# A change to a kernel

A Trainium2 kernel in Tile for eight cores. Each change is traced through the code before it is run; then its result is given, and at the end why.

## The inputs

From the reference program:

~~~python
kernel_name = 'mk_xattn_ffn_d1_seqx_r8_167d5c'
~~~

The reference program's inputs, by name, type and shape, before any split over the cores:

~~~text
x: bfloat16 [32, 128, 128]
ctx_1024: bfloat16 [32, 128, 128]
L0_xattn_Wq: bfloat16 [128, 128]
L0_xattn_bq: bfloat16 [128]
L0_xattn_Wk: bfloat16 [128, 128]
L0_xattn_bk: bfloat16 [128]
L0_xattn_Wv: bfloat16 [128, 128]
L0_xattn_bv: bfloat16 [128]
L0_xattn_Wo: bfloat16 [128, 128]
L0_xattn_bo: bfloat16 [128]
L0_ffn_w_g: bfloat16 [8, 128]
L0_ffn_c_fc: bfloat16 [8, 128, 512]
L0_ffn_c_proj: bfloat16 [8, 512, 128]
~~~

## The kernel

This version passes the check below.

~~~python
import concourse.bass as bass
import concourse.tile as tile
from concourse import mybir
from concourse.masks import make_identity, make_upper_triangular
F32 = mybir.dt.float32
I32 = mybir.dt.int32
BF = mybir.dt.bfloat16
H = mybir.dt.float16
ALU = mybir.AluOpType
ACTF = mybir.ActivationFunctionType
AX = mybir.AxisListType
ET = mybir.EngineType
NB = 4
E = 8
CAP = 1280.0
GROUPS = [list(range(8))]
RSQ8 = 8.0 ** -0.5
DEN_MAX = 1e30
NR = 5
ORDER = """
jk:3:3 st:0 jk:3:1 tc:0:0 jk:3:2 wkm tce:0:A pw:0 st:1 km:0:1 km:1:2 ap:0
pw:1 vm:0:3 kme:0:V tx:0:0 kme:1:A txe:0:V ve:0:A tc:1:1 ap:1 qm:0:2 xb jk:0:2
R qe:0:A tx:1:0 tce:1:V jk:3:2 txe:1:V sx:1:0:0 ones sx:0:0:1 upper km:3:3 km:2:2
qm:1:1 kme:3:V vm:1:0 pm0 perm sx:1:1:0 kme:2:V wgt:3 wge qe:1:V sx:0:1:1 ve:1:V
jk:3:3 ltri sx:3:1:0 av:1:2 jk:0:2 nr:1 sx:2:0:1 sel av:0:3 ct:1:1 jk:0:1 nr:0
sx:2:1:0 jk:2:2 cte:1 ct:0:0 wo:1:2 sx:3:0:1 cte:0 xe:1 wo:0:3 jk:1:2 xe:0 av:2:1
s2:0 jk:3:3 nr:2 av:3:0 pw2:0 jk:3:2 nr:3 ct:2:2 jk:3:3 x1h:0 a2:0 ct:3:3
jk:1:2 cte:3 t2:0:1 cte:2 wo:3:0 fl t2e:0:A wo:2:3 xe:2 lgm:0:2 ur:2:0 xe:3
s2:1 flm:1 ur:1:1 jk:0:4 rt:0 pw2:1 ur:3:0 sq:2:V x1h:1 jk:2:2 a2:1 ur:7:1
fle sq:1:V t2:1:3 jk:2:2 ur:6:0 t2e:1:V sq:3:V lgm:1:0 jk:2:2 rt:1 ur:8:1 jk:2:2
sq:7:V ur:12:0 IF:2 jk:2:3 sq:8:V lr:1 cm:3 dw:2:0 lre cme d1 dw:3
sq:12:V cc sq:6:P ex ur:4:1 d2 ur:11:0 dw:12:1 gr dw:8:3 sq:4:P ur:9:1
dw:6:2 sc:1 dw:7 sq:11:V ur:0:0 sq:9:V ur:14:1 dw:4:0 sc:3 dw:9 sq:0:V ai:1:2
ur:5:0 sc:4 ur:13:1 sq:14:V dw:0:3 dw:1 sq:5:V ac:4 ur:10:0 sc:0 dw:5 sq:13:V
ai:0:3 ac:0 sc:2 ac:1 dw:13 sq:10:V ur:15:1 sc:6 dw:10:0 ac:2 dw:11 ac:3
sq:15:V dw:14:1 em:0 sc:5 dw:15 ac:5 sc:7 ac:6 jk:3:2 ac:7 em:1
"""
def input_shard_spec():
    ax = ("core_a", "core_b", "hbm")
    return {"x": (ax, None, None), "ctx_1024": (ax, None, None)}
def kernel(tc, ins, outs):
    nc = tc.nc
    V, S, G, T = nc.vector, nc.scalar, nc.gpsimd, nc.tensor
    out = outs[0][:]
    ins = {k: v[:] for k, v in ins.items()}
    from contextlib import ExitStack
    with ExitStack() as es:
        es.enter_context(tc.manual_schedule(engines={ET.PE, ET.Activation, ET.DVE, ET.Pool}))
        cst = es.enter_context(tc.tile_pool(name="cst", bufs=1))
        wk = es.enter_context(tc.tile_pool(name="wk", bufs=2))
        ffp = es.enter_context(tc.tile_pool(name="ffp", bufs=3))
        ps = es.enter_context(tc.tile_pool(name="ps", bufs=1, space=bass.MemoryType.PSUM))
        def bank(k, dt=F32):
            return ps.tile([128, 512 if dt == F32 else 1024], dt, tag=f"b{k}", bufs=1, name=f"b{k}")
        def big(k):
            return ps.tile([128, 1024], F32, tag=f"big{k}", bufs=1, name=f"big{k}")
        def act_copy(o, i):
            S.activation(out=o, in_=i, func=ACTF.Copy)
        def dve_copy(o, i):
            V.tensor_copy(out=o, in_=i)
        copy = {"A": act_copy, "V": dve_copy}
        x = cst.tile([128, NB, 128], BF, name="x")
        ctx = cst.tile([128, NB, 128], BF, name="ctx")
        xr = ins["x"].rearrange("b p c -> p b c")
        cr = ins["ctx_1024"].rearrange("b p c -> p b c")
        wts, bia = {}, {}
        def ldw(n, eng):
            t = cst.tile([128, 128], BF, name="w" + n)
            eng.dma_start(out=t[:], in_=ins["L0_xattn_" + n])
            wts[n] = t
        def ldb(n, eng):
            t = cst.tile([128, 1], BF, name="b" + n)
            eng.dma_start(out=t[:], in_=ins["L0_xattn_" + n].rearrange("(p o) -> p o", o=1))
            bia[n] = t
        nc.sync.dma_start(out=x[:, 0:2, :], in_=xr[:, 0:2, :])
        nc.scalar.dma_start(out=ctx[:, 0:2, :], in_=cr[:, 0:2, :])
        ldw("Wk", nc.sync)
        ldw("Wq", nc.scalar)
        nc.sync.dma_start(out=x[:, 2:4, :], in_=xr[:, 2:4, :])
        nc.sync.dma_start(out=ctx[:, 2:4, :], in_=cr[:, 2:4, :])
        ldb("bq", nc.scalar)
        ldw("Wv", nc.sync)
        ldb("bv", nc.sync)
        ldw("Wo", nc.sync)
        bo = cst.tile([128, 128], BF, name="bo")
        nc.sync.dma_start(out=bo[:], in_=ins["L0_xattn_bo"].partition_broadcast(128))
        wg = cst.tile([8, 128], BF, name="wg")
        nc.sync.dma_start(out=wg[:], in_=ins["L0_ffn_w_g"])
        wfc = cst.tile([128, E, 512], BF, name="wfc")
        wpj = cst.tile([128, E, 4, 128], BF, name="wpj")
        for e0 in (0, 4):
            nc.sync.dma_start(out=wfc[:, e0:e0 + 4, :], in_=ins["L0_ffn_c_fc"][e0:e0 + 4].rearrange("e c f -> c e f"))
            nc.sync.dma_start(
                out=wpj[:, e0:e0 + 4, :, :],
                in_=ins["L0_ffn_c_proj"][e0:e0 + 4].rearrange("e (p j) c -> p e j c", j=4),
            )
        jkt = cst.tile([128, 512], BF, name="jkt")
        V.memset(jkt[:], 0.5)
        identb = cst.tile([128, 128], BF, name="identb")
        make_identity(nc, identb[:])
        mh = cst.tile([128, 2], F32, name="mh")
        G.memset(mh[:], -0.5)
        cmask = cst.tile([128, 4, 4, 4, 8], BF, name="cmask")
        V.memset(cmask[:], 0.0)
        for m in range(4):
            V.memset(cmask[:, m, :, m, :], 1.0)
        ident = cst.tile([128, 128], H, name="ident")
        V.tensor_copy(out=ident[:], in_=identb[:])
        vaug = cst.tile([128, NB, 16, 9], BF, name="vaug")
        G.memset(vaug[:], 1.0)
        def flat(ap):
            return ap.rearrange("p b t -> p (b t)")
        hs = [slice(0, 2), slice(2, 4)]
        def persistent(name, shape, dt):
            return cst.tile([128] + shape, dt, name=name)
        ctxT = persistent("ctxT", [NB, 128], BF)
        xn = persistent("xn", [NB, 128], H)
        xnT = persistent("xnT", [NB, 128], H)
        Km = persistent("Km", [NB, 4, 128], H)
        QT = persistent("QT", [NB, 128], H)
        Wkm = persistent("Wkm", [4, 128], BF)
        xb = persistent("xb", [NB, 128], F32)
        x1 = persistent("x1", [NB, 128], F32)
        x1h = persistent("x1h", [NB, 128], H)
        xn2 = persistent("xn2", [NB, 128], H)
        xn2T = persistent("xn2T", [NB, 128], H)
        lg = persistent("lg", [NB, E], F32)
        t8 = persistent("t8", [NB, E], F32)
        ria = persistent("ria", [NB, 16], F32)
        ones = persistent("ones", [128], H)
        ut = persistent("ut", [128], H)
        us = persistent("us", [128], H)
        sel = persistent("sel", [4, 128], H)
        R = persistent("R", [32], F32)
        wgT = persistent("wgT", [8], H)
        perm = persistent("perm", [2, 2, 128], H)
        ltc = persistent("ltc", [8, 8], F32)
        lt = persistent("lt", [8], F32)
        pm = persistent("pm", [16, 2, 8], F32)
        oh = persistent("oh", [NB, 2, E], H)
        w = persistent("w", [NB, E], F32)
        ohf = [oh[:, t].rearrange("p k e -> p (k e)") for t in range(NB)]
        ec = persistent("ec", [8, 16], F32)
        rk = persistent("rk", [NB, 16], F32)
        wo = persistent("wo", [NB, 2, E], F32)
        dd = persistent("dd", [NB], F32)
        ex = persistent("ex", [NB], F32)
        pp = persistent("pp", [NB, 2], F32)
        cnt = persistent("cnt", [16], F32)
        every = [persistent(f"every{h}", [8, 256], BF) for h in range(2)]
        outv = out.rearrange("b s c -> (b s) c").rearrange("(r h p i) c -> h p r (i c)", r=8, h=2, i=2)
        t_ = {}
        def ln_stats(src, key):
            mv = cst.tile([128, 2, 2], F32, name=key + "mv")
            sts = []
            for i in range(2):
                st = cst.tile([128, 6], F32, name=f"{key}st{i}")
                V.bn_stats(out=st[:], in_=src[:, i, :])
                sts.append(st)
            for i in range(2):
                V.bn_aggr(out=mv[:, i, :], in_=sts[i][:])
            rs = cst.tile([128, 2], F32, name=key + "rs")
            V.tensor_scalar_add(out=rs[:], in0=mv[:, :, 1], scalar1=1e-5)
            t_[key] = (mv, rs)
        def ln_pow(key):
            G.tensor_tensor(out=t_[key][1][:], in0=t_[key][1][:], in1=mh[:], op=ALU.pow)
        def ln_apply(src, dst, key):
            mv, rs = t_[key]
            for i in range(2):
                V.tensor_scalar(out=dst[:, i, :], in0=src[:, i, :], scalar1=mv[:, i, 0:1], scalar2=rs[:, i:i + 1],
                                op0=ALU.subtract, op1=ALU.mult)
        def transposes(key, k, src, dt):
            t_[key] = pt = bank(k, dt)
            for i in range(2):
                T.transpose(out=pt[:, i * 128:(i + 1) * 128], in_=src[:, i, :], identity=(identb if dt == BF else ident)[:])
        def wkm():
            V.tensor_tensor(out=Wkm[:], in0=wts["Wk"][:].unsqueeze(1).to_broadcast([128, 4, 128]),
                            in1=cmask[:].rearrange("p m j n d -> p m (j n d)"), op=ALU.mult)
        def km(b, k):
            t_[f"km{b}"] = pk = bank(k)
            for m in range(4):
                T.matmul(out=pk[:, m * 128:(m + 1) * 128], lhsT=Wkm[:, m, :], rhs=ctxT[:, b, :], start=True, stop=True)
        def qm(h, k):
            t_[f"qm{h}"] = pq = bank(k)
            T.matmul(out=pq[:, 0:256], lhsT=wts["Wq"][:], rhs=flat(xnT[:, hs[h], :]), start=True, stop=True)
        def qe(h, e):
            pq = t_[f"qm{h}"]
            if e == "A":
                S.activation(out=flat(QT[:, hs[h], :]), in_=pq[:, 0:256], func=ACTF.Identity, bias=bia["bq"][:])
            else:
                V.tensor_scalar(out=flat(QT[:, hs[h], :]), in0=pq[:, 0:256], scalar1=bia["bq"][:], scalar2=None, op0=ALU.add)
        def vm(h, k):
            t_[f"vm{h}"] = pv = bank(k)
            for i in range(2):
                T.matmul(out=pv[:, i * 128:(i + 1) * 128], lhsT=ctxT[:, 2 * h + i, :], rhs=wts["Wv"][:], start=True, stop=True)
        def ve(h, e):
            copy[e](vaug[:, hs[h], :, 0:8], t_[f"vm{h}"][:, 0:256].rearrange("p (b h d) -> p b h d", b=2, h=16))
        def sx(b, jp, k):
            if f"E{b}" not in t_:
                t_[f"E{b}"] = wk.tile([128, 16, 128], BF, name="Et", bufs=3)
            s = big(k)
            for m in range(4):
                for j in (2 * jp, 2 * jp + 1):
                    r = slice(32 * j, 32 * j + 32)
                    T.matmul(out=s[:, (j % 2) * 512 + m * 128:(j % 2) * 512 + m * 128 + 128], lhsT=Km[r, b, m, :],
                             rhs=QT[r, b, :], start=True, stop=True)
            S.activation(out=t_[f"E{b}"][:, 8 * jp:8 * jp + 8, :], in_=s[:].rearrange("p (h q) -> p h q", h=8),
                         func=ACTF.Exp, scale=RSQ8)
        def heads(a):
            return a[:, 0:144].rearrange("p (h d) -> p h d", h=16)
        def av(b, k):
            t_[f"av{b}"] = a = bank(k)
            for h in range(16):
                T.matmul(out=heads(a)[:, h, :], lhsT=t_[f"E{b}"][:, h, :], rhs=vaug[:, b, h, :], start=True, stop=True)
        def normalise(a, ri, cn):
            V.reciprocal(out=ri, in_=heads(a)[:, :, 8])
            V.tensor_tensor(out=cn.rearrange("p (h d) -> p h d", h=16), in0=heads(a)[:, :, 0:8],
                            in1=ri.unsqueeze(2).to_broadcast([128, 16, 8]), op=ALU.mult)
        def nr(b):
            t_[f"cn{b}"] = cn = wk.tile([128, 128], H, name="cn")
            normalise(t_[f"av{b}"], ria[:, b, :], cn[:])
        def ct(b, k):
            t_[f"ct{b}"] = p = bank(k, H)
            T.transpose(out=p[:, 0:128], in_=t_[f"cn{b}"][:], identity=ident[:])
        def cte(b):
            t_[f"cT{b}"] = cT = wk.tile([128, 128], H, name="cT")
            V.tensor_scalar(out=cT[:], in0=t_[f"ct{b}"][:, 0:128], scalar1=bia["bv"][:], scalar2=None, op0=ALU.add)
        def wom(b, k):
            t_[f"wo{b}"] = po = bank(k)
            T.matmul(out=po[:, 0:128], lhsT=t_[f"cT{b}"][:], rhs=wts["Wo"][:], start=True, stop=True)
        def xe(b):
            V.tensor_tensor(out=x1[:, b, :], in0=t_[f"wo{b}"][:, 0:128], in1=xb[:, b, :], op=ALU.add)
        def lgm(h, k):
            t_[f"lg{h}"] = pl = bank(k)
            tv = flat(xn2T[:, hs[h], :]).rearrange("p (t i) -> p i t", i=2)
            for i in range(2):
                T.matmul(out=pl[:, i * 8:i * 8 + 8], lhsT=tv[:, i, :], rhs=wgT[:], start=True, stop=True)
        def rt(h):
            bs = hs[h]
            V.tensor_copy(out=lg[:, bs, :].rearrange("p b e -> p (b e)"), in_=t_[f"lg{h}"][:, 0:16])
            for i in range(2):
                V.max(out=t8[:, 2 * h + i, :], in_=lg[:, 2 * h + i, :])
            V.tensor_tensor(out=oh[:, bs, 0, :], in0=lg[:, bs, :], in1=t8[:, bs, 0:1].to_broadcast([128, 2, E]), op=ALU.is_equal)
            ge = wk.tile([128, 2, E], H, name="ge")
            V.tensor_tensor(out=ge[:], in0=lg[:, bs, :], in1=t8[:, bs, 1:2].to_broadcast([128, 2, E]), op=ALU.is_ge)
            V.tensor_tensor(out=oh[:, bs, 1, :], in0=ge[:], in1=oh[:, bs, 0, :], op=ALU.subtract)
        def fl():
            dn = wk.tile([128, NB, 16], F32, name="dn")
            V.reciprocal(out=dn[:], in_=ria[:])
            V.tensor_tensor(out=dn[:], in0=dn[:], in1=ria[:], op=ALU.max)
            mx = wk.tile([128, 1], F32, name="mx")
            V.tensor_reduce(out=mx[:], in_=dn[:], axis=AX.XY, op=ALU.max)
            t_["fl"] = f = wk.tile([128, 1], H, name="fl")
            V.tensor_scalar(out=f[:], in0=mx[:], scalar1=DEN_MAX, scalar2=None, op0=ALU.is_gt)
        def flm(k):
            t_["flp"] = pf = bank(k)
            T.matmul(out=pf[:, 0:1], lhsT=ones[:], rhs=t_["fl"][:], start=True, stop=True)
        def fle():
            t_["fi"] = fi = wk.tile([128, 1], I32, name="fi")
            V.tensor_copy(out=fi[:], in_=t_["flp"][:, 0:1])
        def cm(k):
            t_["cm"] = pc = bank(k)
            for t in range(NB):
                T.matmul(out=pc[:, 0:16], lhsT=ones[:], rhs=ohf[t], start=(t == 0), stop=(t == NB - 1))
        def cme():
            V.tensor_copy(out=cnt[:], in_=t_["cm"][:, 0:16])
        def cc():
            with tc.collective(replica_groups=GROUPS, shared_outs=[ec[:]], sems=1) as c:
                (recv,) = c.sems
                inc = c.remote_dma_broadcast_einops(ec[:], cnt[:], remote_sem=recv, repeat="R p f -> S p R f")
                c.wait_inc(recv, inc, acquire=[ec[:]])
        def lr(k):
            t_["lr"] = pr = bank(k)
            for hb in range(2):
                for i in range(2):
                    o = pr[:, (2 * hb + i) * 16:(2 * hb + i) * 16 + 16]
                    mats = [(ones, t) for t in range(2 * hb)] + [(ut, 2 * hb), (ut if i else us, 2 * hb + 1)]
                    for n, (l, t) in enumerate(mats):
                        T.matmul(out=o, lhsT=l[:], rhs=ohf[t], start=(n == 0), stop=(n == len(mats) - 1))
        def lre():
            V.tensor_copy(out=rk[:].rearrange("p b k -> p (b k)"), in_=t_["lr"][:, 0:64])
        def d1():
            V.tensor_tensor(out=dd[:], in0=t8[:, :, 1], in1=t8[:, :, 0], op=ALU.subtract)
        def exq():
            S.activation(out=ex[:], in_=dd[:], func=ACTF.Exp)
        def d2():
            V.tensor_scalar(out=dd[:], in0=ex[:], scalar1=1.0, scalar2=None, op0=ALU.add)
            V.reciprocal(out=pp[:, :, 0], in_=dd[:])
            V.tensor_tensor(out=pp[:, :, 1], in0=ex[:], in1=pp[:, :, 0], op=ALU.mult)
            V.tensor_tensor(out=wo[:], in0=oh[:], in1=pp[:].unsqueeze(3).to_broadcast([128, NB, 2, E]), op=ALU.mult)
        def gr():
            V.tensor_tensor(out=pm[:, :, 0, :], in0=ec[:].rearrange("p r k -> p k r"),
                            in1=lt[:].unsqueeze(1).to_broadcast([128, 16, 8]), op=ALU.mult)
            V.tensor_copy(out=pm[:, 8:16, 1, :], in_=ec[:, :, 0:8].rearrange("p r k -> p k r"))
            off = wk.tile([128, 16], F32, name="off")
            V.tensor_reduce(out=off[:], in_=pm[:], axis=AX.XY, op=ALU.add)
            V.tensor_tensor(out=rk[:], in0=rk[:], in1=off[:].unsqueeze(1).to_broadcast([128, NB, 16]), op=ALU.add)
            V.scalar_tensor_tensor(out=rk[:], in0=rk[:], scalar=CAP, in1=wo[:].rearrange("p b k e -> p b (k e)"),
                                   op0=ALU.is_le, op1=ALU.mult)
            V.tensor_tensor(out=w[:], in0=rk[:, :, 0:8], in1=rk[:, :, 8:16], op=ALU.add)
        A, rs_, yds, scs, accs = {}, {}, {}, {}, {}
        ups, sqs = [], []
        def ur(u, k):
            hb, e = divmod(u, 8)
            h = big(k)
            for j in range(4):
                T.matmul(out=h[:, j * 256:(j + 1) * 256], lhsT=wfc[:, e, j::4], rhs=flat(xn2T[:, hs[hb], :]),
                         start=True, stop=True)
            rs_[u] = r = ffp.tile([128, 1024], BF, name=f"r{u % NR}", bufs=1)
            ups.append(u)
            S.activation(out=r[:], in_=h[:], func=ACTF.Relu)
        def sq(u, e):
            A[u] = a = cst.tile([128, 4, 256], BF, name=f"A{u}")
            sqs.append(u)
            {"V": V, "P": G}[e].tensor_tensor(out=a[:].rearrange("p j t -> p (j t)"), in0=rs_[u][:], in1=rs_[u][:], op=ALU.mult)
        def dw(u, k=None):
            hb, e = divmod(u, 8)
            if u % 2 == 0:
                yds[u // 2] = bank(k)
            yd = yds[u // 2]
            for i in range(2):
                c0 = ((e % 2) * 2 + i) * 128
                for j in range(4):
                    T.matmul(out=yd[:, c0:c0 + 128], lhsT=A[u][:, j, i::2], rhs=wpj[:, e, j, :], start=(j == 0), stop=(j == 3))
        def sc(p):
            hb, q = divmod(p, 4)
            scs[p] = s = ffp.tile([128, 2, 2, 128], BF, name="sc")
            V.tensor_tensor(out=s[:], in0=yds[p][:].rearrange("p (e b c) -> p e b c", e=2, b=2),
                            in1=w[:, hs[hb], 2 * q:2 * q + 2].rearrange("p b e -> p e b").unsqueeze(3).to_broadcast([128, 2, 2, 128]),
                            op=ALU.mult)
        def ai(hb, k):
            accs[hb] = acc = bank(k)
            for i in range(2):
                for bb in range(2):
                    T.matmul(out=acc[:, i * 128:(i + 1) * 128], lhsT=perm[:, i, bb, :], rhs=x1h[:, 2 * hb + bb, :],
                             start=(i == 0 and bb == 0), stop=False, skip_group_check=True)
        def ac(p):
            for z in range(2):
                T.matmul(out=accs[p // 4][:, 0:256], lhsT=identb[:], rhs=scs[p][:, z].rearrange("p b c -> p (b c)"),
                         start=False, stop=(p % 4 == 3 and z == 1), skip_group_check=True)
        def em(hb):
            mine = cst.tile([128, 256], BF, name=f"mine{hb}")
            S.activation(out=mine[:], in_=accs[hb][:, 0:256], func=ACTF.Copy)
            with tc.collective(replica_groups=GROUPS, shared_outs=[every[hb][:]], sems=1) as c:
                (recv,) = c.sems
                inc = c.remote_dma_broadcast_einops(every[hb][:], mine[:], remote_sem=recv, repeat="R p f -> S p R f")
                c.wait_inc(recv, inc, acquire=[every[hb][:]])
            nc.sync.dma_start(out=outv[hb], in_=every[hb][:])
        def slow(k):
            Et = wk.tile([128, 16, 128], BF, name="EtS", bufs=1)
            NM = wk.tile([128, 4, 32], H, name="NM", bufs=1)
            mT = wk.tile([128, 128], H, name="mT", bufs=1)
            ri = wk.tile([128, 16], F32, name="riS", bufs=1)
            cn = wk.tile([128, 128], H, name="cnS", bufs=1)
            cT = wk.tile([128, 128], H, name="cTS", bufs=1)
            Qs = wk.tile([128, 128], H, name="Qs", bufs=1)
            Ks = wk.tile([128, 4, 128], H, name="Ks", bufs=1)
            Vs = wk.tile([128, 16, 9], BF, name="Vs", bufs=1)
            with tc.For_i(0, NB, 1) as b:
                one = bass.ds(b, 1)
                V.tensor_copy(out=Qs[:], in_=QT[:, one, :].rearrange("p o q -> p (o q)"))
                V.tensor_copy(out=Ks[:].rearrange("p m k -> p (m k)"), in_=Km[:, one, :, :].rearrange("p o m k -> p (o m k)"))
                V.tensor_copy(out=Vs[:].rearrange("p h d -> p (h d)"), in_=vaug[:, one, :, :].rearrange("p o h d -> p (o h d)"))
                V.memset(NM[:], 0.0)
                for j in range(4):
                    s = bank(k)
                    r = slice(32 * j, 32 * j + 32)
                    T.matmul(out=s[:], lhsT=Qs[r, :], rhs=Ks[r, :, :].rearrange("p m k -> p (m k)"), start=True, stop=True)
                    V.tensor_reduce(out=NM[:, j, 0:4], in_=s[:].rearrange("p (m k) -> p m k", m=4), axis=AX.X, op=ALU.max,
                                    negate=True)
                mt = bank(k, H)
                T.transpose(out=mt[:, 0:128], in_=NM[:].rearrange("p j m -> p (j m)"), identity=ident[:])
                V.tensor_copy(out=mT[:], in_=mt[:, 0:128])
                for j in range(4):
                    s = bank(k)
                    r = slice(32 * j, 32 * j + 32)
                    for m in range(4):
                        o = s[:, m * 128:m * 128 + 128]
                        T.matmul(out=o, lhsT=Ks[r, m, :], rhs=Qs[r, :], start=True, stop=False)
                        T.matmul(out=o, lhsT=sel[r, m, :], rhs=mT[r, :], start=False, stop=True)
                    S.activation(out=Et[:, 4 * j:4 * j + 4, :], in_=s[:].rearrange("p (h q) -> p h q", h=4), func=ACTF.Exp,
                                 scale=RSQ8)
                a = bank(k)
                for h in range(16):
                    T.matmul(out=heads(a)[:, h, :], lhsT=Et[:, h, :], rhs=Vs[:, h, :], start=True, stop=True)
                normalise(a, ri[:], cn[:])
                c = bank(k, H)
                T.transpose(out=c[:, 0:128], in_=cn[:], identity=ident[:])
                V.tensor_scalar(out=cT[:], in0=c[:, 0:128], scalar1=bia["bv"][:], scalar2=None, op0=ALU.add)
                po = bank(k)
                T.matmul(out=po[:, 0:128], lhsT=cT[:], rhs=wts["Wo"][:], start=True, stop=True)
                V.tensor_tensor(out=x1[:, one, :].rearrange("p o c -> p (o c)"), in0=po[:, 0:128], in1=xb[:, one, :].rearrange("p o c -> p (o c)"), op=ALU.add)
            for h in range(2):
                ln_stats(x1[:, hs[h], :], f"S{h}")
                ln_pow(f"S{h}")
                V.tensor_copy(out=x1h[:, hs[h], :], in_=x1[:, hs[h], :])
                ln_apply(x1[:, hs[h], :], xn2[:, hs[h], :], f"S{h}")
                transposes("St", k, xn2[:, hs[h], :], H)
                V.tensor_copy(out=flat(xn2T[:, hs[h], :]), in_=t_["St"][:, 0:256])
                lgm(h, k)
                rt(h)
            rS = wk.tile([128, 1024], BF, name="rS", bufs=1)
            for u in ups:
                hb, e = divmod(u, 8)
                r = rS if u in sqs else rs_[u]
                for j2 in range(2):
                    h = bank(k)
                    for j in range(2):
                        T.matmul(out=h[:, j * 256:(j + 1) * 256], lhsT=wfc[:, e, 2 * j2 + j::4], rhs=flat(xn2T[:, hs[hb], :]),
                                 start=True, stop=True)
                    S.activation(out=r[:, j2 * 512:(j2 + 1) * 512], in_=h[:], func=ACTF.Relu)
                if u in sqs:
                    V.tensor_tensor(out=A[u][:].rearrange("p j t -> p (j t)"), in0=r[:], in1=r[:], op=ALU.mult)
        def fallback(k):
            val = nc.values_load(t_["fi"][0:1, 0:1], engines=(ET.PE, ET.DVE, ET.Activation, ET.Pool, ET.SP), min_val=0, max_val=128,
                                 skip_runtime_bounds_check_because="a count of at most 128 partitions, only compared")
            with tc.If(val > 0):
                slow(k)
        def t2e(h, e):
            copy[e](flat(xn2T[:, hs[h], :]), t_[f"t2{h}"][:, 0:256])
        def upper():
            make_upper_triangular(nc, ut[:], val=1.0, diag=True)
            make_upper_triangular(nc, us[:], val=1.0, diag=False)
        def permc():
            G.memset(perm[:], 0.0)
            for i in range(2):
                for bb in range(2):
                    G.affine_select(out=perm[:, i, bb, :], in_=perm[:, i, bb, :], pattern=[[-2, 128]],
                                    compare_op=ALU.not_equal, fill=1.0, base=128 * bb - i, channel_multiplier=1)
        def ltri():
            G.memset(ltc[:], 1.0)
            G.affine_select(out=ltc[:], in_=ltc[:], pattern=[[1, 8], [-1, 8]], compare_op=ALU.is_gt, fill=0.0, base=0,
                            channel_multiplier=0)
            pid = nc.gpsimd.partition_id()
            G.tensor_copy(out=lt[:], in_=ltc[:, bass.ds(pid, 1), :].rearrange("p o r -> p (o r)"))
        def wgt(k):
            t_["wgt"] = p = bank(k, BF)
            T.transpose(out=p[:, 0:8], in_=wg[:], identity=identb[0:8, 0:8])
        def keep_warm(k, n):
            p = bank(k)
            for _ in range(n):
                T.matmul(out=p[:, 0:256], lhsT=jkt[:, 0:128], rhs=jkt[:, 0:256], start=True, stop=True)
        tasks = {
            "jk": keep_warm,
            "st": lambda h: ln_stats(x[:, hs[h], :], f"L{h}"),
            "pw": lambda h: ln_pow(f"L{h}"),
            "ap": lambda h: ln_apply(x[:, hs[h], :], xn[:, hs[h], :], f"L{h}"),
            "tc": lambda h, k: transposes(f"tc{h}", k, ctx[:, hs[h], :], BF),
            "tce": lambda h, e: copy[e](flat(ctxT[:, hs[h], :]), t_[f"tc{h}"][:, 0:256]),
            "wkm": wkm, "km": km,
            "kme": lambda b, e: copy[e](Km[:, b].rearrange("p m k -> p (m k)"), t_[f"km{b}"][:]),
            "tx": lambda h, k: transposes(f"tx{h}", k, xn[:, hs[h], :], H),
            "txe": lambda h, e: copy[e](flat(xnT[:, hs[h], :]), t_[f"tx{h}"][:, 0:256]),
            "qm": qm, "qe": qe, "vm": vm, "ve": ve, "sx": sx, "av": av, "nr": nr, "ct": ct, "cte": cte, "wo": wom, "xe": xe,
            "s2": lambda h: ln_stats(x1[:, hs[h], :], f"M{h}"),
            "pw2": lambda h: ln_pow(f"M{h}"),
            "x1h": lambda h: G.tensor_copy(out=x1h[:, hs[h], :], in_=x1[:, hs[h], :]),
            "a2": lambda h: ln_apply(x1[:, hs[h], :], xn2[:, hs[h], :], f"M{h}"),
            "t2": lambda h, k: transposes(f"t2{h}", k, xn2[:, hs[h], :], H),
            "t2e": t2e, "lgm": lgm, "rt": rt, "fl": fl, "flm": flm, "fle": fle, "IF": fallback,
            "cm": cm, "cme": cme, "cc": cc, "lr": lr, "lre": lre, "d1": d1, "ex": exq, "d2": d2, "gr": gr,
            "ur": ur, "sq": sq, "dw": dw, "sc": sc, "ai": ai, "ac": ac, "em": em,
            "xb": lambda: G.tensor_tensor(out=xb[:], in0=x[:], in1=bo[:].unsqueeze(1).to_broadcast([128, NB, 128]), op=ALU.add),
            "ones": lambda: G.memset(ones[:], 1.0),
            "upper": upper, "perm": permc, "ltri": ltri,
            "R": lambda: V.tensor_reduce(out=R[:], in_=identb[:].rearrange("p (j m) -> p m j", j=4), axis=AX.X, op=ALU.add),
            "sel": lambda: G.tensor_copy(out=sel[:], in_=R[:, 0:4].unsqueeze(2).to_broadcast([128, 4, 128])),
            "pm0": lambda: G.memset(pm[:], 0.0),
            "wgt": wgt,
            "wge": lambda: V.tensor_copy(out=wgT[:], in_=t_["wgt"][:, 0:8]),
        }
        for item in ORDER.split():
            name, *args = item.split(":")
            tasks[name](*[int(a) if a.isdigit() else a for a in args])
~~~

## The check

Each version is built for the chip and then run in the instruction-level simulator with its race detector on. The run must end, and the outputs must be finite and agree with the reference within bounds. A version can fail by a data race, a semaphore race, a deadlock, NaN or inf, wrong values, a read of memory that it has not written, or a refusal by the build. The simulator fills memory that was never written with NaN and refuses most reads of bytes that still belong to an earlier tile. Tile gives a tile its slot at its first write; tiles of one tag take their slots in the order in which the code first writes them, while other ready work may be reordered; a deadlock over slots is found when the kernel is built.

## Change 1, to the kernel above

~~~diff
--- before.py
+++ after.py
@@ -18,22 +18,22 @@
 DEN_MAX = 1e30
 NR = 5
 ORDER = """
-jk:3:3 st:0 jk:3:1 tc:0:0 jk:3:2 wkm tce:0:A pw:0 st:1 km:0:1 km:1:2 ap:0
-pw:1 vm:0:3 kme:0:V tx:0:0 kme:1:A txe:0:V ve:0:A tc:1:1 ap:1 qm:0:2 xb jk:0:2
-R qe:0:A tx:1:0 tce:1:V jk:3:2 txe:1:V sx:1:0:0 ones sx:0:0:1 upper km:3:3 km:2:2
-qm:1:1 kme:3:V vm:1:0 pm0 perm sx:1:1:0 kme:2:V wgt:3 wge qe:1:V sx:0:1:1 ve:1:V
-jk:3:3 ltri sx:3:1:0 av:1:2 jk:0:2 nr:1 sx:2:0:1 sel av:0:3 ct:1:1 jk:0:1 nr:0
-sx:2:1:0 jk:2:2 cte:1 ct:0:0 wo:1:2 sx:3:0:1 cte:0 xe:1 wo:0:3 jk:1:2 xe:0 av:2:1
-s2:0 jk:3:3 nr:2 av:3:0 pw2:0 jk:3:2 nr:3 ct:2:2 jk:3:3 x1h:0 a2:0 ct:3:3
-jk:1:2 cte:3 t2:0:1 cte:2 wo:3:0 fl t2e:0:A wo:2:3 xe:2 lgm:0:2 ur:2:0 xe:3
-s2:1 flm:1 ur:1:1 jk:0:4 rt:0 pw2:1 ur:3:0 sq:2:V x1h:1 jk:2:2 a2:1 ur:7:1
-fle sq:1:V t2:1:3 jk:2:2 ur:6:0 t2e:1:V sq:3:V lgm:1:0 jk:2:2 rt:1 ur:8:1 jk:2:2
-sq:7:V ur:12:0 IF:2 jk:2:3 sq:8:V lr:1 cm:3 dw:2:0 lre cme d1 dw:3
-sq:12:V cc sq:6:P ex ur:4:1 d2 ur:11:0 dw:12:1 gr dw:8:3 sq:4:P ur:9:1
-dw:6:2 sc:1 dw:7 sq:11:V ur:0:0 sq:9:V ur:14:1 dw:4:0 sc:3 dw:9 sq:0:V ai:1:2
-ur:5:0 sc:4 ur:13:1 sq:14:V dw:0:3 dw:1 sq:5:V ac:4 ur:10:0 sc:0 dw:5 sq:13:V
-ai:0:3 ac:0 sc:2 ac:1 dw:13 sq:10:V ur:15:1 sc:6 dw:10:0 ac:2 dw:11 ac:3
-sq:15:V dw:14:1 em:0 sc:5 dw:15 ac:5 sc:7 ac:6 jk:3:2 ac:7 em:1
+jk:3:1 jk:3:3 jk:3:2 st:0 jk:3:1 tc:0:0 wkm jk:3:3 pw:0 tce:0:A st:1 jk:3:1
+km:1:1 vm:0:2 ap:0 km:0:3 kme:1:A pw:1 ve:0:A tx:0:0 tc:1:1 kme:0:A txe:0:V tce:1:V
+qm:0:2 xb ap:1 km:2:0 qe:0:A km:3:3 R vm:1:1 kme:2:V sx:1:0:0 ones sx:1:1:1
+upper kme:3:V tx:1:2 wgt:0 ve:1:V pm0 jk:3:4 txe:1:V wge ltri sx:0:1:0 qm:1:3
+jk:0:3 qe:1:V sx:0:0:1 av:1:1 sel jk:3:3 nr:1 sx:3:1:0 jk:3:2 ct:1:2 jk:3:2 sx:2:1:1
+cte:1 av:0:0 jk:2:1 nr:0 sx:3:0:0 jk:2:2 ct:0:3 jk:2:1 sx:2:0:1 cte:0 wo:0:1 jk:3:3
+xe:0 av:3:2 s2:0 jk:3:3 x1h:0 av:2:0 jk:1:1 nr:3 t2:0:3 pw2:0 jk:1:1 t2e:0:V
+ct:3:1 nr:2 lgm:0:2 ur:3:0 cte:3 fl ct:2:3 ur:0:1 cte:2 flm:0 rt:0 wo:1:1
+ur:1:0 xe:1 fle s2:1 x1h:1 ur:4:1 sq:0:V ur:5:0 pw2:1 t2:1:3 sq:3:V ur:2:1
+t2e:1:V sq:4:V lgm:1:2 ur:8:0 rt:1 ur:9:1 sq:2:V IF:1 jk:1:1 lr:0 d1 cm:3
+dw:4:2 lre cme dw:0:0 cc ex ur:7:0 sq:8:V sq:5:P ur:13:1 d2 dw:8:3
+dw:2:1 gr sq:1:P ur:6:0 dw:3 ur:10:1 sq:13:V dw:5 sc:1 sq:6:P ur:11:0 sc:2
+dw:1 sq:10:V ai:0:1 ur:15:1 sc:0 dw:10:2 sq:7:P sq:11:V ur:12:0 sq:9:V dw:6:0 sq:15:V
+ur:14:1 dw:9 sq:12:V ac:0 dw:11 sc:4 dw:7 sq:14:P sc:5 dw:12:3 sc:3 dw:13
+ai:1:2 ac:4 sc:6 ac:5 dw:14:0 dw:15 ac:6 ac:1 sc:7 ac:2 ac:3 ac:7
+em:0 em:1
 """
 def input_shard_spec():
     ax = ("core_a", "core_b", "hbm")
@@ -61,7 +61,7 @@
         copy = {"A": act_copy, "V": dve_copy}
         x = cst.tile([128, NB, 128], BF, name="x")
         ctx = cst.tile([128, NB, 128], BF, name="ctx")
-        xr = ins["x"].rearrange("b p c -> p b c")
+        xr = ins["x"].rearrange("b s c -> (b s) c").rearrange("(h p i) c -> p h i c", h=2, i=2)
         cr = ins["ctx_1024"].rearrange("b p c -> p b c")
         wts, bia = {}, {}
         def ldw(n, eng):
@@ -72,11 +72,11 @@
             t = cst.tile([128, 1], BF, name="b" + n)
             eng.dma_start(out=t[:], in_=ins["L0_xattn_" + n].rearrange("(p o) -> p o", o=1))
             bia[n] = t
-        nc.sync.dma_start(out=x[:, 0:2, :], in_=xr[:, 0:2, :])
+        nc.sync.dma_start(out=x[:, 0:2, :], in_=xr[:, 0, :, :])
         nc.scalar.dma_start(out=ctx[:, 0:2, :], in_=cr[:, 0:2, :])
         ldw("Wk", nc.sync)
         ldw("Wq", nc.scalar)
-        nc.sync.dma_start(out=x[:, 2:4, :], in_=xr[:, 2:4, :])
+        nc.sync.dma_start(out=x[:, 2:4, :], in_=xr[:, 1, :, :])
         nc.sync.dma_start(out=ctx[:, 2:4, :], in_=cr[:, 2:4, :])
         ldb("bq", nc.scalar)
         ldw("Wv", nc.sync)
@@ -126,6 +126,8 @@
         xn2T = persistent("xn2T", [NB, 128], H)
         lg = persistent("lg", [NB, E], F32)
         t8 = persistent("t8", [NB, E], F32)
+        cT = persistent("cT", [2, 2, 2, 64], H)
+        rs2 = persistent("rs2", [NB], F32)
         ria = persistent("ria", [NB, 16], F32)
         ones = persistent("ones", [128], H)
         ut = persistent("ut", [128], H)
@@ -133,7 +135,6 @@
         sel = persistent("sel", [4, 128], H)
         R = persistent("R", [32], F32)
         wgT = persistent("wgT", [8], H)
-        perm = persistent("perm", [2, 2, 128], H)
         ltc = persistent("ltc", [8, 8], F32)
         lt = persistent("lt", [8], F32)
         pm = persistent("pm", [16, 2, 8], F32)
@@ -164,6 +165,19 @@
             t_[key] = (mv, rs)
         def ln_pow(key):
             G.tensor_tensor(out=t_[key][1][:], in0=t_[key][1][:], in1=mh[:], op=ALU.pow)
+        def ln2_centre(h):
+            mv = cst.tile([128, 2, 2], F32, name=f"M{h}mv")
+            for i in range(2):
+                st = wk.tile([128, 6], F32, name=f"M{i}st")
+                V.bn_stats(out=st[:], in_=x1[:, 2 * h + i, :])
+                V.bn_aggr(out=mv[:, i, :], in_=st[:])
+            for i in range(2):
+                V.tensor_scalar(out=xn2[:, 2 * h + i, :], in0=x1[:, 2 * h + i, :], scalar1=mv[:, i, 0:1], scalar2=None,
+                                op0=ALU.subtract)
+            t_[f"M{h}"] = mv
+        def ln2_pow(h):
+            G.tensor_scalar(out=rs2[:, hs[h]], in0=t_[f"M{h}"][:, :, 1], scalar1=1e-5, scalar2=None, op0=ALU.add)
+            G.tensor_tensor(out=rs2[:, hs[h]], in0=rs2[:, hs[h]], in1=mh[:], op=ALU.pow)
         def ln_apply(src, dst, key):
             mv, rs = t_[key]
             for i in range(2):
@@ -184,11 +198,12 @@
             t_[f"qm{h}"] = pq = bank(k)
             T.matmul(out=pq[:, 0:256], lhsT=wts["Wq"][:], rhs=flat(xnT[:, hs[h], :]), start=True, stop=True)
         def qe(h, e):
-            pq = t_[f"qm{h}"]
+            o = QT[:, hs[h], :].rearrange("p b (i q) -> p i b q", i=2)
+            i = t_[f"qm{h}"][:, 0:256].rearrange("p (i b q) -> p i b q", i=2, b=2)
             if e == "A":
-                S.activation(out=flat(QT[:, hs[h], :]), in_=pq[:, 0:256], func=ACTF.Identity, bias=bia["bq"][:])
+                S.activation(out=o, in_=i, func=ACTF.Identity, bias=bia["bq"][:])
             else:
-                V.tensor_scalar(out=flat(QT[:, hs[h], :]), in0=pq[:, 0:256], scalar1=bia["bq"][:], scalar2=None, op0=ALU.add)
+                V.tensor_scalar(out=o, in0=i, scalar1=bia["bq"][:], scalar2=None, op0=ALU.add)
         def vm(h, k):
             t_[f"vm{h}"] = pv = bank(k)
             for i in range(2):
@@ -223,18 +238,19 @@
             t_[f"ct{b}"] = p = bank(k, H)
             T.transpose(out=p[:, 0:128], in_=t_[f"cn{b}"][:], identity=ident[:])
         def cte(b):
-            t_[f"cT{b}"] = cT = wk.tile([128, 128], H, name="cT")
-            V.tensor_scalar(out=cT[:], in0=t_[f"ct{b}"][:, 0:128], scalar1=bia["bv"][:], scalar2=None, op0=ALU.add)
-        def wom(b, k):
-            t_[f"wo{b}"] = po = bank(k)
-            T.matmul(out=po[:, 0:128], lhsT=t_[f"cT{b}"][:], rhs=wts["Wo"][:], start=True, stop=True)
-        def xe(b):
-            V.tensor_tensor(out=x1[:, b, :], in0=t_[f"wo{b}"][:, 0:128], in1=xb[:, b, :], op=ALU.add)
+            V.tensor_scalar(out=cT[:, b // 2, :, b % 2, :], in0=t_[f"ct{b}"][:, 0:128].rearrange("p (i q) -> p i q", i=2),
+                            scalar1=bia["bv"][:], scalar2=None, op0=ALU.add)
+        def wom(h, k):
+            t_[f"wo{h}"] = po = bank(k)
+            for i in range(2):
+                T.matmul(out=po[:, i * 128:(i + 1) * 128], lhsT=cT[:, h, i].rearrange("p b q -> p (b q)"), rhs=wts["Wo"][:],
+                         start=True, stop=True)
+        def xe(h):
+            V.tensor_tensor(out=flat(x1[:, hs[h], :]), in0=t_[f"wo{h}"][:, 0:256], in1=flat(xb[:, hs[h], :]), op=ALU.add)
         def lgm(h, k):
             t_[f"lg{h}"] = pl = bank(k)
-            tv = flat(xn2T[:, hs[h], :]).rearrange("p (t i) -> p i t", i=2)
-            for i in range(2):
-                T.matmul(out=pl[:, i * 8:i * 8 + 8], lhsT=tv[:, i, :], rhs=wgT[:], start=True, stop=True)
+            for i in range(2):
+                T.matmul(out=pl[:, i * 8:i * 8 + 8], lhsT=xn2T[:, 2 * h + i, :], rhs=wgT[:], start=True, stop=True)
         def rt(h):
             bs = hs[h]
             V.tensor_copy(out=lg[:, bs, :].rearrange("p b e -> p (b e)"), in_=t_[f"lg{h}"][:, 0:16])
@@ -281,11 +297,14 @@
             V.tensor_copy(out=rk[:].rearrange("p b k -> p (b k)"), in_=t_["lr"][:, 0:64])
         def d1():
             V.tensor_tensor(out=dd[:], in0=t8[:, :, 1], in1=t8[:, :, 0], op=ALU.subtract)
+            V.tensor_tensor(out=dd[:], in0=dd[:], in1=rs2[:], op=ALU.mult)
         def exq():
             S.activation(out=ex[:], in_=dd[:], func=ACTF.Exp)
         def d2():
             V.tensor_scalar(out=dd[:], in0=ex[:], scalar1=1.0, scalar2=None, op0=ALU.add)
-            V.reciprocal(out=pp[:, :, 0], in_=dd[:])
+            V.tensor_tensor(out=rs2[:], in0=rs2[:], in1=rs2[:], op=ALU.mult)
+            V.reciprocal(out=dd[:], in_=dd[:])
+            V.tensor_tensor(out=pp[:, :, 0], in0=dd[:], in1=rs2[:], op=ALU.mult)
             V.tensor_tensor(out=pp[:, :, 1], in0=ex[:], in1=pp[:, :, 0], op=ALU.mult)
             V.tensor_tensor(out=wo[:], in0=oh[:], in1=pp[:].unsqueeze(3).to_broadcast([128, NB, 2, E]), op=ALU.mult)
         def gr():
@@ -321,7 +340,7 @@
             for i in range(2):
                 c0 = ((e % 2) * 2 + i) * 128
                 for j in range(4):
-                    T.matmul(out=yd[:, c0:c0 + 128], lhsT=A[u][:, j, i::2], rhs=wpj[:, e, j, :], start=(j == 0), stop=(j == 3))
+                    T.matmul(out=yd[:, c0:c0 + 128], lhsT=A[u][:, j, i * 128:(i + 1) * 128], rhs=wpj[:, e, j, :], start=(j == 0), stop=(j == 3))
         def sc(p):
             hb, q = divmod(p, 4)
             scs[p] = s = ffp.tile([128, 2, 2, 128], BF, name="sc")
@@ -330,10 +349,7 @@
                             op=ALU.mult)
         def ai(hb, k):
             accs[hb] = acc = bank(k)
-            for i in range(2):
-                for bb in range(2):
-                    T.matmul(out=acc[:, i * 128:(i + 1) * 128], lhsT=perm[:, i, bb, :], rhs=x1h[:, 2 * hb + bb, :],
-                             start=(i == 0 and bb == 0), stop=False, skip_group_check=True)
+            T.matmul(out=acc[:, 0:256], lhsT=ident[:], rhs=flat(x1h[:, hs[hb], :]), start=True, stop=False, skip_group_check=True)
         def ac(p):
             for z in range(2):
                 T.matmul(out=accs[p // 4][:, 0:256], lhsT=identb[:], rhs=scs[p][:, z].rearrange("p b c -> p (b c)"),
@@ -352,7 +368,7 @@
             mT = wk.tile([128, 128], H, name="mT", bufs=1)
             ri = wk.tile([128, 16], F32, name="riS", bufs=1)
             cn = wk.tile([128, 128], H, name="cnS", bufs=1)
-            cT = wk.tile([128, 128], H, name="cTS", bufs=1)
+            cTs = wk.tile([128, NB, 128], H, name="cTs", bufs=1)
             Qs = wk.tile([128, 128], H, name="Qs", bufs=1)
             Ks = wk.tile([128, 4, 128], H, name="Ks", bufs=1)
             Vs = wk.tile([128, 16, 9], BF, name="Vs", bufs=1)
@@ -386,15 +402,15 @@
                 normalise(a, ri[:], cn[:])
                 c = bank(k, H)
                 T.transpose(out=c[:, 0:128], in_=cn[:], identity=ident[:])
-                V.tensor_scalar(out=cT[:], in0=c[:, 0:128], scalar1=bia["bv"][:], scalar2=None, op0=ALU.add)
-                po = bank(k)
-                T.matmul(out=po[:, 0:128], lhsT=cT[:], rhs=wts["Wo"][:], start=True, stop=True)
-                V.tensor_tensor(out=x1[:, one, :].rearrange("p o c -> p (o c)"), in0=po[:, 0:128], in1=xb[:, one, :].rearrange("p o c -> p (o c)"), op=ALU.add)
+                V.tensor_scalar(out=cTs[:, one, :].rearrange("p o q -> p (o q)"), in0=c[:, 0:128], scalar1=bia["bv"][:],
+                                scalar2=None, op0=ALU.add)
             for h in range(2):
-                ln_stats(x1[:, hs[h], :], f"S{h}")
-                ln_pow(f"S{h}")
+                V.tensor_copy(out=cT[:, h], in_=cTs[:, hs[h], :].rearrange("p b (i q) -> p i b q", i=2))
+                wom(h, k)
+                xe(h)
+                ln2_centre(h)
+                ln2_pow(h)
                 V.tensor_copy(out=x1h[:, hs[h], :], in_=x1[:, hs[h], :])
-                ln_apply(x1[:, hs[h], :], xn2[:, hs[h], :], f"S{h}")
                 transposes("St", k, xn2[:, hs[h], :], H)
                 V.tensor_copy(out=flat(xn2T[:, hs[h], :]), in_=t_["St"][:, 0:256])
                 lgm(h, k)
@@ -421,12 +437,6 @@
         def upper():
             make_upper_triangular(nc, ut[:], val=1.0, diag=True)
             make_upper_triangular(nc, us[:], val=1.0, diag=False)
-        def permc():
-            G.memset(perm[:], 0.0)
-            for i in range(2):
-                for bb in range(2):
-                    G.affine_select(out=perm[:, i, bb, :], in_=perm[:, i, bb, :], pattern=[[-2, 128]],
-                                    compare_op=ALU.not_equal, fill=1.0, base=128 * bb - i, channel_multiplier=1)
         def ltri():
             G.memset(ltc[:], 1.0)
             G.affine_select(out=ltc[:], in_=ltc[:], pattern=[[1, 8], [-1, 8]], compare_op=ALU.is_gt, fill=0.0, base=0,
@@ -452,17 +462,15 @@
             "tx": lambda h, k: transposes(f"tx{h}", k, xn[:, hs[h], :], H),
             "txe": lambda h, e: copy[e](flat(xnT[:, hs[h], :]), t_[f"tx{h}"][:, 0:256]),
             "qm": qm, "qe": qe, "vm": vm, "ve": ve, "sx": sx, "av": av, "nr": nr, "ct": ct, "cte": cte, "wo": wom, "xe": xe,
-            "s2": lambda h: ln_stats(x1[:, hs[h], :], f"M{h}"),
-            "pw2": lambda h: ln_pow(f"M{h}"),
+            "s2": ln2_centre, "pw2": ln2_pow,
             "x1h": lambda h: G.tensor_copy(out=x1h[:, hs[h], :], in_=x1[:, hs[h], :]),
-            "a2": lambda h: ln_apply(x1[:, hs[h], :], xn2[:, hs[h], :], f"M{h}"),
             "t2": lambda h, k: transposes(f"t2{h}", k, xn2[:, hs[h], :], H),
             "t2e": t2e, "lgm": lgm, "rt": rt, "fl": fl, "flm": flm, "fle": fle, "IF": fallback,
             "cm": cm, "cme": cme, "cc": cc, "lr": lr, "lre": lre, "d1": d1, "ex": exq, "d2": d2, "gr": gr,
             "ur": ur, "sq": sq, "dw": dw, "sc": sc, "ai": ai, "ac": ac, "em": em,
             "xb": lambda: G.tensor_tensor(out=xb[:], in0=x[:], in1=bo[:].unsqueeze(1).to_broadcast([128, NB, 128]), op=ALU.add),
             "ones": lambda: G.memset(ones[:], 1.0),
-            "upper": upper, "perm": permc, "ltri": ltri,
+            "upper": upper, "ltri": ltri,
             "R": lambda: V.tensor_reduce(out=R[:], in_=identb[:].rearrange("p (j m) -> p m j", j=4), axis=AX.X, op=ALU.add),
             "sel": lambda: G.tensor_copy(out=sel[:], in_=R[:, 0:4].unsqueeze(2).to_broadcast([128, 4, 128])),
             "pm0": lambda: G.memset(pm[:], 0.0),
~~~

### Trace

1. The diff, hunk by hunk.
- ORDER: new schedule; `a2` and `perm` gone; `wo`/`xe` per half; all bank numbers changed.
- `xr` and the two x loads: token h·256+2p+i goes to `x[p, 2h+i]`.
- New persistents `cT` [2,2,2,64] and `rs2` [4]; `perm`, `permc` removed.
- `ln2_centre`/`ln2_pow`: `xn2` is only centred; `rs2` holds rstd; new wk tags `M0st`, `M1st`.
- `qe`, `cte`: 4-D permuting access patterns; `wom`/`xe` per half; `lgm` takes contiguous slots.
- `d1`/`d2`: fold in `rs2`.
- `dw`: contiguous lhsT; `ai`: one identity matmul.
- `slow`: `cTs`, then per-half `wom`, `xe`, `ln2_*`.

2. Layout. Is each token matched to its batch? Batch b = 2h+bb holds local tokens bb·128+s, so 2p+i has bb = p//64, q = p%64, s = 2q+i. `xnT` columns of half h are (i,p) = (i,bb,q), which is the input view `"p (i b q)"`. The output view writes `QT[:, 2h+bb, i*64+q]`, so `QT[:, b]` holds only queries of batch b, in order (i,q). `ct` gives columns (i,q); `cte` writes `cT[:, h, i, bb, q]`; `cT[:, h, i]` flattened as (b q) is p. `wom` puts token (p,i) at `po[p, i*128:]`, which matches `flat(xb[:, hs[h]])`. `outv` uses `(r h p i)`, so `ai` needs the identity only. `lgm` and `dw` take column block i, the same tokens as the former `i::2`; `lr` therefore sees its former token order.

3. Algebra. Centred logits equal true logits divided by rstd, rstd > 0, so top-2 is unchanged. `d1` multiplies the gap by `rs2`. relu(c·y)² = c²·relu(y)², and `d2` squares `rs2` into `pp[:,:,0]`; `pp[:,:,1] = ex*pp0` inherits it. `rs2[p, 2h+i]` indexes like `t8`. `d1` reads `rs2` before `d2` squares it, by program order; `pw2:0` and `pw2:1` write both halves earlier. `A` and `r` are bf16, so unnormalised squares do not overflow. Pool operands of `ln2_pow` are all SBUF.

4. Attention banks, each allocation against the readers of the previous tile.
- b0: `tc:0:0`→`tce:0`; `tx:0:0`→`txe:0`; `km:2:0`→`kme:2`; `wgt:0`→`wge`; `av:0:0`→`nr:0`; `av:2:0`→`nr:2`; `flm:0`→`fle`; then `lr:0`.
- b1: `km:1:1`→`kme:1`; `tc:1:1`→`tce:1`; `vm:1:1`→`ve:1`; `av:1:1`→`nr:1`; `jk:1:1`; `wo:0:1`→`xe:0`; two `jk:1:1`; `ct:3:1`→`cte:3`; `wo:1:1`→`xe:1`; `IF:1`.
- b2: `vm:0:2`→`ve:0`; `qm:0:2`→`qe:0`; `tx:1:2`→`txe:1`; `ct:1:2`→`cte:1`; `jk:2`; `av:3:2`→`nr:3`; `lgm:0:2`→`rt:0`; `lgm:1:2`→`rt:1`.
- b3: `jk`s; `km:0:3`→`kme:0`; `km:3:3`→`kme:3`; `jk:3:4`; `qm:1:3`→`qe:1`; `jk`s; `ct:0:3`→`cte:0`; `jk`s; `t2:0:3`→`t2e:0`; `ct:2:3`→`cte:2`; `t2:1:3`→`t2e:1`; `cm:3`→`cme`.
Every reader precedes the next allocation of its bank.

5. Producers before consumers. `sx:1`, `sx:0` follow `qe:0`, `kme:1`, `kme:0`; `sx:3`, `sx:2` follow `qe:1`, `kme:3`, `kme:2`. `wo:0` follows `cte:1`, `cte:0`; `wo:1` follows `cte:3`, `cte:2`. `fl` follows all four `nr`. `t2:h` follows `s2:h`, which now writes `xn2`; `ai` follows `x1h`.

6. Tag `Et`, `bufs=3`. First writes: E1 (`sx:1:0`), E0 (`sx:0:1`), E3 (`sx:3:1`), E2 (`sx:2:1`). E2 is the fourth and needs E1's slot; `av:1:1` precedes `sx:3:1`, so the slot frees. Tag `cn`, two slots: cn1, cn0, cn3 (after `ct:1`), cn2 (after `ct:0`). `M0st`/`M1st` are read by `bn_aggr` on the next line.

7. Tags `r{u % 5}`, one slot each; does a second `ur` write precede the `sq` that frees the slot?
- r0: ur0, sq0, ur5, sq5:P, ur10, sq10, ur15, sq15.
- r1: ur1, sq1:P, ur6, sq6:P, ur11, sq11.
- r2: ur2, sq2, ur7, sq7:P, ur12, sq12.
- r3: ur3, sq3, ur8, sq8, ur13, sq13.
- r4: ur4, sq4, ur9, sq9, ur14, sq14:P.
All alternate. At `IF:1`, `ups` = 3,0,1,4,5,2,8,9 and `sqs` = 0,3,4,2. `slow` rewrites `rs_[1]`, `rs_[5]`, `rs_[8]`, `rs_[9]` (r1, r0, r3, r4), each the current holder of its tag.

8. FFN banks after the If.
- b2: `dw:4:2` yd2 (dw5, `sc:2`), `dw:10:2` yd5 (dw11, `sc:5`), `ai:1:2`.
- b0: lr→`lre`, `dw:0:0` yd0 (dw1, `sc:0`), `dw:6:0` yd3 (dw7, `sc:3`), `dw:14:0` yd7 (dw15, `sc:7`).
- b3: cm→`cme`, `dw:8:3` yd4 (dw9, `sc:4`), `dw:12:3` yd6 (dw13, `sc:6`).
- b1: `dw:2:1` yd1 (dw3, `sc:1`), `ai:0:1`.
Each `dw:u` follows `sq:u`: dw1 after `sq:1:P`, dw9 after `sq:9`, dw7 after `sq:7:P`, dw14 after `sq:14:P`. The open partial groups: each `dw` group opens and closes four matmuls before the next `start`, and earlier columns keep their data. `ai` starts once over columns 0:256 and the `ac` matmuls add onto set bits; no `jk` touches b1 or b2 meanwhile.

9. Tag `sc`: `ffp.tile(..., name="sc")` in `ffp` with `bufs=3`, freed by `ac(p)` on PE. The order of sc and ac in the new ORDER: `sc:1`, `sc:2`, `sc:0`, `ac:0`, `sc:4`, `sc:5`, `sc:3`, `ai:1:2`, `ac:4`, `sc:6`, `ac:5`, `ac:6`, `ac:1`, `sc:7`, `ac:2`, `ac:3`, `ac:7`.
- `sc:1`, `sc:2`, `sc:0` take the three slots.
- `ac:0` frees s0; `sc:4` takes it. Live: s1, s2, s4.
- `sc:5` needs a fourth slot. Readers: s1 by `ac:1`, s2 by `ac:2`, s4 by `ac:4`.
Can `ac:4` run first? It accumulates into `accs[1]`, written by `ai:1:2`, which allocates b2; b2 holds yd5, whose reader is `sc:5` itself. So `ac:4` waits on `sc:5`.
Can `ac:1` or `ac:2` run first? By data they need only s1, s2 and `accs[0]`. But `tc.manual_schedule(engines={ET.PE, ...})` covers PE, and the ORDER string sets its stream; `ac:1` stands behind `ai:1:2` and `dw:12:3`, and the Trainium skill, TensorE page, states that matmuls stay in program order. `ai:1:2` waits for `sc:5`. The cycle: `sc:5` waits for a slot, the slot waits for `ac:1`/`ac:2`/`ac:4`, these sit behind `ai:1:2`, which waits for `sc:5`. The definition of `manual_schedule` is not among the printed lines.

10. Control count on the passing order: `sc:1`, `sc:3`, `sc:4`, `ac:4`, `sc:0`, `ac:0`, `sc:2`, `ac:1`, `sc:6`, `ac:2`, `ac:3`, `sc:5`, `ac:5`, `sc:7`. Live tiles peak at three, which agrees with `bufs=3`. The new order reaches five (s1, s2, s4, s5, s3), and the diff leaves `ffp` at three. Even a pool of four would stall at `sc:3`, which precedes `ac:4` in program order on a chain behind `sc:5` only; that case does not arise here.

11. Weighing. Layout, algebra, bank reuse and the `Et`, `cn`, `r` tags close. A refusal of the 4-D views in `qe` or `cte` is possible but unsupported by any printed line; each has three free dims. The `sc` tag overflows its three slots at `sc:5`, with a cycle through `ai:1:2` and bank b2. A slot deadlock is found at build, before any value is computed. The forecast is a deadlock; a pass would require PE to hoist `ac:1` ahead of `ai:1:2`, against the manual schedule.

Verdict before the run: it deadlocks (chance of passing: 6 in 100).

### Result

The version deadlocked.

~~~text
concourse.bass_interp.DeadlockException: Deadlock detected!
Tile sc_1135 (needed by I-1136, InstTensorTensor from kernel.py::347) is waiting for a slot of tag 'sc' (without tag= or offset=, a tile's tag is its name) of pool 'ffp' (bufs=3); all of that tag's slots are held by sc_1029, sc_1040, sc_1123.
Tile b2_1156 (needed by I-1157, InstMatmult from kernel.py::352) is waiting for a slot of tag 'b2' (without tag= or offset=, a tile's tag is its name) of pool 'ps' (bufs=1); all of that tag's slots are held by b2_1063.
If the tiles on a line above must be live at the same time, raise bufs= for their tag or give some of them another tag.
Core 0, ins I-1147, InstTensorTensor from kernel.py::347 deadlocked waiting for instruction I-1136, InstTensorTensor from kernel.py::347 to start in instruction I-1147
Core 0, ins I-1158, InstMatmult from kernel.py::355 deadlocked waiting for instruction I-1157, InstMatmult from kernel.py::352 to start in instruction I-1158
Core 0, ins I-1159, InstMatmult from kernel.py::355 deadlocked waiting for instruction I-1158, InstMatmult from kernel.py::355 to start in instruction I-1159
Core 0, ins I-1161, InstTensorTensor from kernel.py::347 deadlocked waiting for instruction I-1147, InstTensorTensor from kernel.py::347 to start in instruction I-1161
Core 0, ins I-1162, InstMatmult from kernel.py::355 deadlocked waiting for instruction I-1136, InstTensorTensor from kernel.py::347 to complete in instruction I-1162
Core 0, ins I-1162, InstMatmult from kernel.py::355 deadlocked waiting for instruction I-1159, InstMatmult from kernel.py::355 to start in instruction I-1162
Core 0, ins I-1163, InstMatmult from kernel.py::355 deadlocked waiting for instruction I-1136, InstTensorTensor from kernel.py::347 to complete in instruction I-1163
Core 0, ins I-1165, InstMatmult from kernel.py::343 deadlocked waiting for instruction I-1163, InstMatmult from kernel.py::355 to start in instruction I-1165
[cut]
~~~

## Trying a fix

Step 9 found it: `sc_1135` is `sc:5`, the holders `sc_1029`, `sc_1040`, `sc_1123` are `sc:1`, `sc:2`, `sc:4`, and `b2_1156` is `ai:1:2` behind yd5 in `b2_1063`. The repair must supply the five live tiles of step 10, keeping the new order.

~~~diff
--- before.py
+++ after.py
@@ -344,5 +344,5 @@
         def sc(p):
             hb, q = divmod(p, 4)
-            scs[p] = s = ffp.tile([128, 2, 2, 128], BF, name="sc")
+            scs[p] = s = ffp.tile([128, 2, 2, 128], BF, name="sc", bufs=5)
             V.tensor_tensor(out=s[:], in0=yds[p][:].rearrange("p (e b c) -> p e b c", e=2, b=2),
                             in1=w[:, hs[hb], 2 * q:2 * q + 2].rearrange("p b e -> p e b").unsqueeze(3).to_broadcast([128, 2, 2, 128]),
~~~

With five slots `sc:5` and `sc:3` start at once, so `ai:1:2` gets b2; `ac:4` then frees a slot for `sc:6`, and `ac:5` frees one before `sc:7`. Two more tiles cost 2 KiB per partition, against about 208 KiB usable and roughly 120 KiB counted. A fault that the deadlock hid, in the permuted views or in values, remains possible; the layout and the bank order were recounted without finding one. Chance of passing: 88 in 100.

The patched version passed the check.

The run confirms that five slots end the deadlock and that the check finds no second fault; a chip run was not made. The patch cures the fault for the check, keeps the change and its order, and gives up two more `sc` tiles of SBUF. "must supply the five live tiles" is too strong: by the code a fourth slot is enough, though that was not run. No other printed tag needs mending.

## Why change 1 failed

The deciding rule comes from the message: a tile waits while all slots of its tag are held. The stream order comes from the code and from the message's "to start" lines. The same `sc` line with `bufs=3` stood in the original kernel, whose order kept at most three of these tiles live, so only the new order exposed it.

On a chip. The build stops while the instructions are being ordered, so no program exists and nothing reaches a chip.

The trace in hindsight. Step 9 decided it, with the right cycle; the live counts of step 10, three and five, recount correctly. Step 9 rested on the unprinted `manual_schedule`; the message's "to start" chain on PE (`ai:1:2`, `ac:4`, `ac:5`, `dw:14`) shows that the code's order is kept there. The lines for `ac:1` and `ac:2` are cut; both follow `dw:14` in the same stream.

False steps, none decisive:
- Step 4 lists "`jk:1:1`; `wo:0:1`". No `jk` uses b1 between `av:1:1` and `wo:0:1`; only the two after `xe:0` precede `ct:3:1`.
- Steps 1 and 11 call `cte` "4-D" with "three free dims". `cT[:, b // 2, :, b % 2, :]` has two, (i, q); `qe` has three.
- Step 1 says "all bank numbers changed". `tc:0:0`, `tx:0:0`, `tc:1:1`, `qm:0:2`, `km:3:3` and `cm:3` keep their banks.
- Step 4 claims each allocation but leaves out `jk:0:3`, which takes b0 between `wge` and `av:0:0`. Nothing reads its tile, so the conclusion stands.

One step needs care in reading. Step 10 says that a pool of four "would stall at `sc:3`". That holds as a wait only, and by the code it is not a deadlock: `sc:5` takes the fourth slot and frees `b2`, and `ai:1:2` and `ac:4` need nothing from `sc:3`, so `ac:4` frees a slot. That case was not run.

The possible refusal raised in step 11 is settled: the patched version keeps `qe` and `cte` unchanged and passes.

To carry over. When a hand-written instruction order is rearranged, count the live tiles of every rotating tag against its `bufs`. Where the count is exceeded, check whether the readers that would free a slot sit in their engine's stream behind an instruction that itself waits on the blocked write, for example through a one-slot PSUM tag.
